# Accumulation flags of the transposed-row fill of psPre in the source-fetch stage

A Trainium2 kernel in raw Bass, reviewed for correctness before it was run.

## The reference

~~~python
import numpy as np
import jax
import jax.numpy as jnp
def _softmax(x, axis=-1):
    return jax.nn.softmax(x, axis=axis)
def _gelu(x):
    return jax.nn.gelu(x, approximate=True)
def _silu(x):
    return jax.nn.silu(x)
def _sigmoid(x):
    return jax.nn.sigmoid(x)
def _layernorm(x, axis=-1, eps=1e-05):
    m = jnp.mean(x, axis=axis, keepdims=True)
    v = jnp.var(x, axis=axis, keepdims=True)
    return (x - m) / jnp.sqrt(v + eps)
def _scatter_add(tgt, idx, src, axis=0):
    return tgt.at[idx].add(src)
def _segment_sum(src, seg, n):
    return jax.ops.segment_sum(src, seg, n)
kernel_name = 'mk_gnn_resnorm_d1_gnn_r32_a23689'
def setup_inputs(seed: int=0):
    np.random.seed(seed)
    _w = jnp.asarray
    def _rec_inputs():
        import jax
        import jax.numpy as jnp
        _gk = jax.random.key(seed)
        x = -0.0005121 + 1.001 * jax.random.normal(jax.random.fold_in(_gk, 1), (3125, 64), jnp.float32)
        _s = jax.random.randint(jax.random.fold_in(_gk, 2), (50000,), 0, 3125, jnp.int32)
        _d = jax.random.randint(jax.random.fold_in(_gk, 3), (50000,), 0, 3125, jnp.int32)
        _loop = jnp.arange(3125, dtype=jnp.int32)
        src = jnp.concatenate([_s, _d, _loop])
        dst = jnp.concatenate([_d, _s, _loop])
        _o = jnp.argsort(dst, stable=True)
        src = src[_o]
        dst = dst[_o]
        edge_weight1 = jax.random.uniform(jax.random.fold_in(_gk, 12), (103125, 1), jnp.float32, 0.0, 0.999999)
        return (x, src, dst, edge_weight1)
    x, src, dst, edge_weight1 = _rec_inputs()
    def _L0_gnn_setup():
        import jax, jax.numpy as jnp
        import numpy as np
        N_NODES = 50000
        N_EDGES = 25000
        NODE_NF = 64
        HIDDEN_NF = 128
        def _linear_params(key, fan_in, fan_out):
            kw, kb = jax.random.split(key)
            bound = 1.0 / np.sqrt(fan_in)
            W = jax.random.uniform(kw, (fan_in, fan_out), minval=-bound, maxval=bound, dtype=jnp.float32)
            b = jax.random.uniform(kb, (fan_out,), minval=-bound, maxval=bound, dtype=jnp.float32)
            return (W, b)
        key = jax.random.key(seed)
        ks = jax.random.split(key, 8)
        h = jax.random.normal(ks[0], (N_NODES, NODE_NF), dtype=jnp.float32)
        row = jax.random.randint(ks[1], (N_EDGES,), 0, N_NODES)
        col = jax.random.randint(ks[2], (N_EDGES,), 0, N_NODES)
        dist = jax.random.uniform(ks[3], (N_EDGES, 1), dtype=jnp.float32)
        eW1, eb1 = _linear_params(ks[4], 2 * NODE_NF + 1, HIDDEN_NF)
        eW2, eb2 = _linear_params(ks[5], HIDDEN_NF, HIDDEN_NF)
        nW1, nb1 = _linear_params(ks[6], HIDDEN_NF + NODE_NF, HIDDEN_NF)
        nW2, nb2 = _linear_params(ks[7], HIDDEN_NF, NODE_NF)
        return {'h': h, 'row': row, 'col': col, 'dist': dist, 'eW1': eW1, 'eb1': eb1, 'eW2': eW2, 'eb2': eb2, 'nW1': nW1, 'nb1': nb1, 'nW2': nW2, 'nb2': nb2}
    _L0_gnn_all = _L0_gnn_setup()
    _L0_gnn_in = {k: v for k, v in _L0_gnn_all.items() if k in ('eW1', 'eb1', 'eW2', 'eb2', 'nW1', 'nb1', 'nW2', 'nb2')}
    del _L0_gnn_all
    return {'x': x, 'src': src, 'dst': dst, 'edge_weight1': edge_weight1, 'L0_gnn_eW1': _L0_gnn_in['eW1'], 'L0_gnn_eb1': _L0_gnn_in['eb1'], 'L0_gnn_eW2': _L0_gnn_in['eW2'], 'L0_gnn_eb2': _L0_gnn_in['eb2'], 'L0_gnn_nW1': _L0_gnn_in['nW1'], 'L0_gnn_nb1': _L0_gnn_in['nb1'], 'L0_gnn_nW2': _L0_gnn_in['nW2'], 'L0_gnn_nb2': _L0_gnn_in['nb2']}
def reference(x, src, dst, edge_weight1, L0_gnn_eW1, L0_gnn_eb1, L0_gnn_eW2, L0_gnn_eb2, L0_gnn_nW1, L0_gnn_nb1, L0_gnn_nW2, L0_gnn_nb2):
    import jax
    import jax.numpy as jnp
    def _L0_gnn_ref(h, row, col, dist, eW1, eb1, eW2, eb2, nW1, nb1, nW2, nb2):
        import jax, jax.numpy as jnp
        import numpy as np
        N_NODES = 50000
        N_EDGES = 25000
        NODE_NF = 64
        HIDDEN_NF = 128
        def _linear_params(key, fan_in, fan_out):
            kw, kb = jax.random.split(key)
            bound = 1.0 / np.sqrt(fan_in)
            W = jax.random.uniform(kw, (fan_in, fan_out), minval=-bound, maxval=bound, dtype=jnp.float32)
            b = jax.random.uniform(kb, (fan_out,), minval=-bound, maxval=bound, dtype=jnp.float32)
            return (W, b)
        edge_in = jnp.concatenate([h[row], h[col], dist], axis=1)
        e = jax.nn.silu(edge_in @ eW1 + eb1)
        e = jax.nn.silu(e @ eW2 + eb2)
        agg = jax.ops.segment_sum(e, row, num_segments=h.shape[0])
        node_in = jnp.concatenate([h, agg], axis=1)
        out = jax.nn.silu(node_in @ nW1 + nb1) @ nW2 + nb2
        return out
    x = _layernorm(x + _L0_gnn_ref(x, src, dst, edge_weight1, L0_gnn_eW1, L0_gnn_eb1, L0_gnn_eW2, L0_gnn_eb2, L0_gnn_nW1, L0_gnn_nb1, L0_gnn_nW2, L0_gnn_nb2), axis=-1)
    return x
_drawn_inputs = setup_inputs
def setup_inputs(seed=0):
    import zlib
    import numpy as np
    out = dict(_drawn_inputs(seed))
    spreads = {}
    factors = {'edge_weight1': 28.347, 'L0_gnn_nb1': 4.079}
    for name, (base, spread) in spreads.items():
        noise = np.random.default_rng([zlib.crc32(name.encode()), seed]).standard_normal(out[name].shape)
        drawn = base * np.exp(spread * noise) if base else spread * noise
        out[name] = jnp.asarray(drawn.astype(out[name].dtype))
    for name, factor in factors.items():
        out[name] = (out[name] * factor).astype(out[name].dtype)
    return out
~~~

## The kernel before

This version gave wrong values:

~~~text
output 0 (3125, 64): relative error 3.685e-01 (under 2e-2 is asked for); farthest at (137, 54): 1.369261622428894 for -0.5227351188659668
~~~

~~~python
import concourse.bass as bass
from concourse import mybir
from concourse.alu_op_type import AluOpType as ALU
from contextlib import ExitStack
F32, I32 = mybir.dt.float32, mybir.dt.int32
BF16, I16 = mybir.dt.bfloat16, mybir.dt.int16
ACT = mybir.ActivationFunctionType
AX = mybir.AxisListType
PARTS = 3
JT = 4
def bass_gnn_resnorm(nc, x, src, dst, weight, eW1, eb1, eW2, eb2, nW1, nb1, nW2, nb2, out):
    N, D = x.shape
    E = src.shape[0]
    H = eW2.shape[0]
    P = 128
    CH = JT * P
    NBK = -(-N // P)
    NB1 = NBK + 1
    C = -(-E // (CH * PARTS))
    C += C % 2
    NC = PARTS * C
    T = NC * JT
    LAG = C + 4
    RW = H + 1
    FULL, REST = E // P, E % P
    G7 = -(-T // P)
    GL = G7 - 1
    BG = 512 // C
    BGS = [(b, min(b + BG, NB1)) for b in range(0, NB1, BG)]
    NG = [(b, min(b + 4, NBK)) for b in range(0, NBK, 4)]
    NLAST = N - (NBK - 1) * P
    rows_hbm = nc.dram_tensor("rows_hbm", [NC * CH, RW], F32).ap()
    dst_hbm = nc.dram_tensor("dst_hbm", [T, P], I16).ap()
    ctx = ExitStack()
    with ctx:
        def sb(name, shape, dt):
            return ctx.enter_context(nc.sbuf_tensor(name, shape, dt))
        def sem(name):
            return ctx.enter_context(nc.semaphore(name))
        src_e = sb("src_e", [P, T], F32)
        w_e = sb("w_e", [P, T], F32)
        pos_i = sb("pos_i", [P, T], I32)
        lo_i = sb("lo_i", [1, 2, NC], I32)
        items_i = sb("items_i", [1, 2, NC + 1], I32)
        ident = sb("ident", [P, P], F32)
        ident16 = sb("ident16", [P, P], BF16)
        upper = sb("upper", [P, P], BF16)
        ones16 = sb("ones16", [P, P], BF16)
        node_f = sb("node_f", [P, NBK * P], F32)
        node16 = sb("node16", [P, NBK * P], I16)
        node_p = sb("node_p", [P, NBK], F32)
        w1c = sb("w1c", [P, H], F32)
        wP = sb("wP", [D, H], F32)
        wQ = sb("wQ", [D, H], F32)
        w2 = sb("w2", [H, H], F32)
        nwx = sb("nwx", [D, H], F32)
        nwa = sb("nwa", [H, H], F32)
        nw2 = sb("nw2", [H, D], F32)
        nb1_c = sb("nb1_c", [H, 1], F32)
        nb2_r = sb("nb2_r", [P, D], F32)
        bias3 = sb("bias3", [3, 2, JT, H], BF16)
        sel = sb("sel", [3, 3], F32)
        idle = sb("idle", [1, 3], I32)
        xs = sb("xs", [P, NBK, D], F32)
        xT = sb("xT", [D, NBK * P], F32)
        P3 = sb("P3", [P, NBK, 3, H], BF16)
        Q3 = sb("Q3", [P, NBK, 3, H], BF16)
        early_ctx = ExitStack()
        def early(name, shape, dt):
            return early_ctx.enter_context(nc.sbuf_tensor(name, shape, dt))
        src_nat = early("src_nat", [P, G7, P], I32)
        dst_nat = early("dst_nat", [P, G7, P], I32)
        w_nat = early("w_nat", [P, G7, P], F32)
        blk_i = early("blk_i", [P, G7, P], I32)
        srcf_nat = early("srcf_nat", [P, G7, P], F32)
        blkf_nat = early("blkf_nat", [P, G7, P], F32)
        dst16 = early("dst16", [P, G7, P], I16)
        blk_e = early("blk_e", [P, PARTS, JT, C], BF16)
        hot = early("hot", [P, 2, NB1, JT, C], BF16)
        rank = early("rank", [P, NB1, C], F32)
        count = early("count", [P, NB1, C], F32)
        zeros = early("zeros", [P, NB1 * C], F32)
        upto = early("upto", [P, NB1, C], F32)
        before = early("before", [P, NB1, C], F32)
        posf = early("posf", [P, PARTS, JT, C], F32)
        mm_nat = early("mm_nat", [P, 2, G7], F32)
        lo_f = early("lo_f", [1, 2, NC], F32)
        hi_f = early("hi_f", [1, 2, NC], F32)
        num_f = early("num_f", [1, 2, NC], F32)
        items_f = early("items_f", [1, 2, NC], F32)
        edge0 = early("edge0", [1, NC], F32)
        edge1 = early("edge1", [1, NC], F32)
        past = early("past", [1, C, NBK], F32)
        bias = early("bias", [3, 2, H], F32)
        bias_hi = early("bias_hi", [3, 2, H], BF16)
        bias_r1 = early("bias_r1", [3, 2, H], F32)
        bias_mid = early("bias_mid", [3, 2, H], BF16)
        bias_r2 = early("bias_r2", [3, 2, H], F32)
        bias_sel = early("bias_sel", [3, 2, H], F32)
        rest = early("rest", [P, 4, H], F32)
        early_ctx.close()
        aggT = sb("aggT", [H, NBK * P], F32)
        dst_b = sb("dst_b", [P, 2, CH], I16)
        hot_d = sb("hot_d", [P, 2 * CH], BF16)
        rows = sb("rows", [P, 2, JT, RW], F32)
        sorted_in = sb("sorted_in", [P, 2, JT, RW], F32)
        src_k = sb("src_k", [P, 2, JT], F32)
        hot_s = sb("hot_s", [P, 2 * CH], BF16)
        hotT_s = sb("hotT_s", [P, 2 * CH], BF16)
        hot_f = sb("hot_f", [P, 2 * CH], F32)
        e1T = sb("e1T", [H, 2, CH], F32)
        e2 = sb("e2", [P, 2, JT, H], F32)
        hid = sb("hid", [H, 2, CH], F32)
        y = sb("y", [P, NBK, D], F32)
        sq = sb("sq", [P, NBK, D], F32)
        mean = sb("mean", [P, NBK], F32)
        var = sb("var", [P, NBK], F32)
        std = sb("std", [P, NBK], F32)
        rstd = sb("rstd", [P, NBK], F32)
        where = sb("where", [P, 2, JT], I32)
        ps = ctx.enter_context(nc.psum_tensor("ps", [P, 8, 512], F32))
        psR = [ps[:, q, :] for q in (0, 1)]
        psT = ps[:, 2, :].bitcast(BF16)
        psPre = [ps[:, q, :] for q in (3, 4)]
        psE = [ps[:, q, :] for q in (5, 6)]
        psAgg = ps[:, 7, :]
        s_src, s_dst, s_w, s_par, s_x = sem("s_src"), sem("s_dst"), sem("s_w"), sem("s_par"), sem("s_x")
        pads_set, consts_set, tri_set = sem("pads_set"), sem("consts_set"), sem("tri_set")
        dv = sem("dv")
        edges_f, edges_T, edges_out = sem("edges_f"), sem("edges_T"), sem("edges_out")
        x_T, x_T_out = sem("x_T"), sem("x_T_out")
        pq_made, pq_split, pq_hi, pq_r1 = sem("pq_made"), sem("pq_split"), sem("pq_hi"), sem("pq_r1")
        pq_mid = sem("pq_mid")
        hot_made, ranked, rank_read = sem("hot_made"), sem("ranked"), sem("rank_read")
        counted, count_read = sem("counted"), sem("count_read")
        mm_made, mm_rows = sem("mm_made"), sem("mm_rows")
        dst16_made, dst16_out = sem("dst16_made"), sem("dst16_out")
        tables = sem("tables")
        dst_in = [sem("dst_in0"), sem("dst_in1")]
        hot_d_made, dst_fetched, rows_made = sem("hot_d_made"), sem("dst_fetched"), sem("rows_made")
        scattered = [sem("scattered0"), sem("scattered1")]
        rows_in = [sem("rows_in0"), sem("rows_in1")]
        rows_turned, src_taken = sem("rows_turned"), sem("src_taken")
        hot_s_made, hot_turned, hotT_made = sem("hot_s_made"), sem("hot_turned"), sem("hotT_made")
        src_fetched, e1_made, h2_made, e2_made = sem("src_fetched"), sem("e1_made"), sem("h2_made"), sem("e2_made")
        hot_f_made, summed, agg_added = sem("hot_f_made"), sem("summed"), sem("agg_added")
        node_h, node_s, node_o, node_y = sem("node_h"), sem("node_s"), sem("node_o"), sem("node_y")
        var_made, std_made, y_made, s_out = sem("var_made"), sem("std_made"), sem("y_made"), sem("s_out")
        bias_made, chunk_begun = sem("bias_made"), sem("chunk_begun")
        block = ctx.enter_context(nc.Block())
        def items_of(eng, c, which):
            first = eng.value_load(items_i[0:1, which, bass.ds(c, 1)], min_val=0, max_val=NC * NBK)
            last = eng.value_load(items_i[0:1, which, bass.ds(c + 1, 1)], min_val=1, max_val=NC * NBK)
            lo = eng.value_load(lo_i[0:1, which, bass.ds(c, 1)], min_val=0, max_val=NBK - 1)
            return first, last, lo
        def item_loop(eng, items):
            first, last, lo = items
            with eng.Fori(first, last) as g:
                yield g, (lo + g - first).with_bounds(min_val=0, max_val=NBK - 1)
        FREE = 2
        def was_done(k):
            return k + 1
        def is_done(k):
            return k + 1 + FREE
        def run_steps(eng, step):
            for q in (0, 1):
                step(q, q, None, 0, None, None)
            with eng.Fori(1, LAG // 2) as i:
                for q in (0, 1):
                    step(q, 2 * i + q, None, i, None, None)
            for q in (0, 1):
                step(q, LAG + q, q, LAG // 2, 0, "first" if q == 0 else "second")
            with eng.Fori(LAG // 2 + 1, NC // 2) as i:
                for q in (0, 1):
                    step(q, 2 * i + q, 2 * i + q - LAG, i, i - LAG // 2, "all")
            with eng.Fori((NC - LAG) // 2, NC // 2) as i:
                for q in (0, 1):
                    step(q, None, 2 * i + q, None, i, "all")
            for q in (0, 1):
                step(q, None, NC + q, None, NC // 2, "last but one" if q == 0 else "last")
        FETCHES = ("first", "second", "all")
        SECOND = ("second", "all", "last but one")
        SUMS = ("all", "last but one", "last")
        @block.sync
        def _(sp):
            def edges(nat, flat, s):
                sp.dma_start(nat[:, 0:GL, :], flat[0:GL * P * P].rearrange("(g p e) -> p g e", p=P, e=P)).then_inc(s, 16)
                sp.dma_start(nat[0:FULL - GL * P, GL, :],
                             flat[GL * P * P:FULL * P].rearrange("(p e) -> p e", e=P)).then_inc(s, 16)
                sp.dma_start(nat[FULL - GL * P:FULL - GL * P + 1, GL, 0:REST],
                             flat[FULL * P:E].rearrange("(p e) -> p e", p=1)).then_inc(s, 16)
            sp.wait_ge(pads_set, 1)
            edges(dst_nat, dst, s_dst)
            edges(src_nat, src, s_src)
            edges(w_nat, weight.rearrange("e o -> (e o)"), s_w)
            sp.wait_ge(dst16_made, 1)
            sp.dma_start(dst_hbm[0:GL * P, :].rearrange("(g p) e -> p g e", p=P), dst16[:, 0:GL, :]).then_inc(dst16_out, 16)
            sp.dma_start(dst_hbm[GL * P:T, :], dst16[0:T - GL * P, GL, :]).then_inc(dst16_out, 16)
            sp.wait_ge(dst16_out, 32)
            sp.wait_ge(tables, 1)
            def load_dst(q, a):
                if not isinstance(a, int):
                    sp.wait_ge(rows_made, was_done(a))
                sp.dma_start(dst_b[:, q, :], dst_hbm[bass.ds(a * JT, JT), :].rearrange("(o j) e -> o (j e)", o=1)
                             .broadcast_to([P, CH])).then_inc(dst_in[q], 16)
            def load_sorted(q, b, ready):
                if not isinstance(b, int):
                    free = sp.snap(was_done(b))
                    if not isinstance(ready, int):
                        ready = sp.snap(ready)
                    sp.wait_ge(rows_turned, free)
                    sp.wait_ge(src_taken, free)
                for s in scattered:
                    sp.wait_ge(s, ready)
                sp.dma_start(sorted_in[:, q, :, :],
                             rows_hbm[bass.ds(b * CH, CH), :].rearrange("(j p) f -> p j f", p=P)).then_inc(rows_in[q], 16)
            PER = 16 * JT
            for q in (0, 1):
                load_dst(q, q)
            with sp.Fori(1, LAG // 2) as i:
                for q in (0, 1):
                    load_dst(q, 2 * i + q)
            for q in (0, 1):
                sp.wait_ge(rows_made, was_done(LAG + q))
                load_dst(q, LAG + q)
                load_sorted(q, q, PER * (C // 2))
            with sp.Fori(LAG // 2 + 1, NC // 2) as i:
                for q in (0, 1):
                    load_dst(q, 2 * i + q)
                    load_sorted(q, 2 * i + q - LAG, PER * (i - (LAG - C) // 2))
            with sp.Fori(NC // 2, NC // 2 + (LAG - C) // 2) as i:
                for q in (0, 1):
                    load_sorted(q, 2 * i + q - LAG, PER * (i - (LAG - C) // 2))
            with sp.Fori((NC - C) // 2, NC // 2) as i:
                for q in (0, 1):
                    load_sorted(q, 2 * i + q, PER * (NC // 2))
            sp.wait_ge(y_made, 1)
            sp.dma_start(out[0:(NBK - 1) * P, :].rearrange("(b p) f -> p b f", p=P), y[:, 0:NBK - 1, :]).then_inc(s_out, 16)
            sp.dma_start(out[(NBK - 1) * P:N, :], y[0:NLAST, NBK - 1, :]).then_inc(s_out, 16)
            sp.wait_ge(s_out, 32)
        @block.gpsimd
        def _(pool):
            G = nc.gpsimd
            G.memset(src_nat[:, GL, :], NBK * P)
            G.memset(dst_nat[:, GL, :], N - 1)
            G.memset(w_nat[:, GL, :], 0.0).then_inc(pads_set, 1)
            G.memset(xs[:, NBK - 1, :], 0.0).then_inc(pads_set, 1)
            G.memset(ident[:], 0.0)
            G.memset(upper[:], 1.0)
            G.memset(sel[:], 0.0).then_inc(tri_set, 1)
            pool.wait_ge(tri_set, 1)
            G.affine_select(out=ident[:], in_=ident[:], compare_op=ALU.not_equal, fill=1.0, base=0,
                            pattern=[[-1, P]], channel_multiplier=1)
            G.affine_select(out=sel[:], in_=sel[:], compare_op=ALU.not_equal, fill=1.0, base=0,
                            pattern=[[-1, 3]], channel_multiplier=1)
            G.affine_select(out=upper[:], in_=upper[:], compare_op=ALU.is_gt, fill=0.0, base=0,
                            pattern=[[1, P]], channel_multiplier=-1)
            for to, pattern, base, up in ((node_f, [[1, NBK * P]], 0, 0), (node16, [[1, NBK * P]], 0, 0),
                                          (node_p, [[P, NBK]], 0, 1), (edge0, [[CH, NC]], 0, 0),
                                          (edge1, [[CH, NC]], CH - 1, 0)):
                G.iota(to[:], pattern, base=base, channel_multiplier=up, allow_small_or_imprecise_dtypes=True)
            G.memset(idle[:], 0)
            G.memset(ones16[:], 1.0).then_inc(consts_set, 1)
            pool.wait_ge(consts_set, 1)
            with pool.Fori(0, NC // 2) as i:
                for q in (0, 1):
                    pool.wait_ge(rows_made, is_done(2 * i + q))
                    G.tensor_tensor(idle[:, 1 + q:2 + q], idle[:, 0:1], idle[:, 0:1], ALU.add).then_inc(chunk_begun, 1)
                    for j in range(JT):
                        G.indirect_dma_start(
                            rows_hbm[:, :], bass.IndirectOffsetOnAxis(ap=where[:, q, j:j + 1], axis=0),
                            rows[:, q, j, :], None).then_inc(scattered[q], 16)
        @block.scalar
        def _(act):
            S = nc.scalar
            act.dma_start(xs[:, 0:NBK - 1, :], x[0:(NBK - 1) * P, :].rearrange("(b p) f -> p b f", p=P)).then_inc(s_x, 16)
            act.wait_ge(pads_set, 2)
            act.dma_start(xs[0:NLAST, NBK - 1, :], x[(NBK - 1) * P:N, :]).then_inc(s_x, 16)
            for to, frm in ((wP[:], eW1[0:D, :]), (wQ[:], eW1[D:2 * D, :]), (w2[:], eW2[:, :]),
                            (nwx[:], nW1[H * 0:D, :]), (nwa[:], nW1[D:D + H, :]), (nw2[:], nW2[:, :]),
                            (nb1_c[:], nb1.rearrange("(p o) -> p o", o=1)),
                            (w1c[:], eW1[2 * D:2 * D + 1, :].broadcast_to([P, H])),
                            (nb2_r[:], nb2.rearrange("(o f) -> o f", o=1).broadcast_to([P, D])),
                            (bias[:, 0, :], eb1.rearrange("(o f) -> o f", o=1).broadcast_to([3, H])),
                            (bias[:, 1, :], eb2.rearrange("(o f) -> o f", o=1).broadcast_to([3, H]))):
                act.dma_start(to, frm).then_inc(s_par, 16)
            for s in (e1_made, e2_made, hotT_made):
                act.sem_inc(s, FREE)
            act.wait_ge(tables, 1)
            def step(q, b, kind):
                if kind in FETCHES:
                    items = items_of(act, b, 1)
                    for g, _ in item_loop(act, items):
                        half = bass.ds((g % 2) * CH, CH)
                        act.wait_ge(hot_turned, is_done(g))
                        act.wait_ge(src_fetched, was_done(g))
                        S.activation(hotT_s[:, half], psT[:, half], ACT.Copy).then_inc(hotT_made, 1)
                    act.wait_ge(src_fetched, items[1] + FREE)
                    act.wait_ge(h2_made, was_done(b))
                    S.activation(e1T[:, q, :], psPre[q], ACT.Silu).then_inc(e1_made, 1)
                if kind in SECOND:
                    c = b - 1
                    act.wait_ge(h2_made, is_done(c))
                    if kind != "second":
                        before_c = act.value_load(items_i[0:1, 1, bass.ds(c - 1, 1)], min_val=0, max_val=NC * NBK)
                        act.wait_ge(summed, before_c + FREE)
                    S.activation(e2[:, 1 - q, :, :].rearrange("p j f -> p (j f)"), psE[1 - q], ACT.Silu).then_inc(e2_made, 1)
            for q in (0, 1):
                step(q, q, "first" if q == 0 else "second")
            with act.Fori(1, NC // 2) as i:
                for q in (0, 1):
                    step(q, 2 * i + q, "all")
            step(0, NC, "last but one")
            for n, (b0, b1) in enumerate(NG):
                act.wait_ge(node_h, n + 1)
                if n >= 2:
                    act.wait_ge(node_o, n - 1)
                S.activation(hid[:, n % 2, 0:(b1 - b0) * P], psPre[n % 2][:, 0:(b1 - b0) * P], ACT.Silu,
                             bias=nb1_c[:, 0:1]).then_inc(node_s, 1)
            act.wait_ge(var_made, 1)
            S.activation(std[:], var[:], ACT.Sqrt).then_inc(std_made, 1)
        @block.vector
        def _(dve):
            V = nc.vector
            chain = [0]
            def link(ins):
                chain[0] += 1
                ins.then_inc(dv, 1)
                dve.wait_ge(dv, chain[0])
            for s in (rows_made, src_taken):
                dve.sem_inc(s, FREE)
            V.memset(zeros[:], 0.0)
            link(V.memset(items_i[:], 0))
            dve.wait_ge(s_dst, 48)
            V.tensor_copy(dst16[:], dst_nat[:]).then_inc(dst16_made, 1)
            link(V.tensor_scalar(blk_i[:], dst_nat[:], 7, None, ALU.arith_shift_right))
            V.tensor_reduce(mm_nat[:, 0, :], blk_i[:], AX.X, ALU.min)
            V.tensor_reduce(mm_nat[:, 1, :], blk_i[:], AX.X, ALU.max).then_inc(mm_made, 1)
            dve.wait_ge(s_src, 48)
            V.tensor_copy(srcf_nat[:], src_nat[:])
            dve.wait_ge(mm_made, 1)
            link(V.tensor_scalar(blk_i[:], src_nat[:], 7, None, ALU.arith_shift_right))
            V.tensor_copy(blkf_nat[:], blk_i[:]).then_inc(edges_f, 1)
            for n, to in enumerate((src_e, w_e, None)):
                dve.wait_ge(edges_T, n + 1)
                got = ps[:, 2 * n:2 * n + 2, :].rearrange("p a b -> p (a b)")[:, 0:T]
                if to is not None:
                    V.tensor_copy(to[:], got).then_inc(edges_out, 1)
                else:
                    for k in range(PARTS):
                        ins = V.tensor_copy(blk_e[:, k].rearrange("p j c -> p c j"),
                                            got[:, k * C * JT:(k + 1) * C * JT].rearrange("p (c j) -> p c j", j=JT))
                    ins.then_inc(edges_out, 1)
            dve.wait_ge(edges_out, 3)
            def make_hot(k):
                for b in range(NB1):
                    ins = V.tensor_scalar(hot[:, k % 2, b, :, :], blk_e[:, k], float(b), None, ALU.is_equal)
                ins.then_inc(hot_made, 1)
            make_hot(0)
            make_hot(1)
            dve.wait_ge(s_par, 16 * 11)
            dve.wait_ge(consts_set, 1)
            link(V.tensor_copy(bias_hi[:], bias[:]))
            link(V.tensor_tensor(bias_r1[:], bias[:], bias_hi[:], ALU.subtract))
            link(V.tensor_copy(bias_mid[:], bias_r1[:]))
            link(V.tensor_tensor(bias_r2[:], bias_r1[:], bias_mid[:], ALU.subtract))
            link(V.tensor_scalar(bias_sel[:], bias_hi[:], sel[:, 0:1], None, ALU.mult))
            link(V.scalar_tensor_tensor(bias_sel[:], bias_mid[:], sel[:, 1:2], bias_sel[:], ALU.mult, ALU.add))
            link(V.scalar_tensor_tensor(bias_sel[:], bias_r2[:], sel[:, 2:3], bias_sel[:], ALU.mult, ALU.add))
            for j in range(JT):
                V.tensor_copy(bias3[:, :, j, :], bias_sel[:])
            V.tensor_copy(ident16[:], ident[:]).then_inc(bias_made, 1)
            for n, (b0, b1) in enumerate(NG):
                dve.wait_ge(x_T, n + 1)
                V.tensor_copy(xT[:, b0 * P:b1 * P], ps[0:D, 6 + n % 2, 0:(b1 - b0) * P]).then_inc(x_T_out, 1)
            n = 0
            for W3 in (Q3, P3):
                for b0, b1 in NG:
                    k = b1 - b0
                    got = ps[:, 6 + n % 2, 0:k * H].rearrange("p (b f) -> p b f", b=k)
                    dve.wait_ge(pq_made, n + 1)
                    link(V.tensor_copy(W3[:, b0:b1, 0, :], got))
                    link(V.tensor_tensor(rest[:, 0:k, :], got, W3[:, b0:b1, 0, :], ALU.subtract))
                    link(V.tensor_copy(W3[:, b0:b1, 1, :], rest[:, 0:k, :]))
                    V.tensor_tensor(W3[:, b0:b1, 2, :], rest[:, 0:k, :], W3[:, b0:b1, 1, :], ALU.subtract).then_inc(pq_split, 1)
                    n += 1
                    dve.wait_ge(pq_split, n)
            turn = 0
            for k in range(PARTS):
                for b0, b1 in BGS:
                    dve.wait_ge(ranked, turn + 1)
                    V.tensor_copy(count[:, b0:b1, :].rearrange("p b c -> p (b c)"),
                                  ps[:, turn % 6, 0:(b1 - b0) * C]).then_inc(rank_read, 1)
                    turn += 1
                dve.wait_ge(rank_read, turn)
                link(V.tensor_tensor_scan(upto[:].rearrange("p b c -> p (b c)"), count[:].rearrange("p b c -> p (b c)"),
                                          zeros[:], float(k * C * CH), ALU.add, ALU.add))
                link(V.tensor_tensor(before[:], upto[:], count[:], ALU.subtract))
                for j in range(JT):
                    for b0, b1 in BGS:
                        dve.wait_ge(ranked, turn + 1)
                        got = ps[:, turn % 6, 0:(b1 - b0) * C].rearrange("p (b c) -> p b c", b=b1 - b0)
                        V.tensor_tensor(rank[:, b0:b1, :], got, before[:, b0:b1, :], ALU.add).then_inc(rank_read, 1)
                        turn += 1
                    dve.wait_ge(rank_read, turn)
                    link(V.tensor_tensor(rank[:], rank[:], hot[:, k % 2, :, j, :], ALU.mult))
                    link(V.tensor_reduce(posf[:, k, j, :], rank[:].rearrange("p b c -> p c b"), AX.X, ALU.add))
                V.tensor_copy(pos_i[:, k * C * JT:(k + 1) * C * JT].rearrange("p (c j) -> p j c", j=JT), posf[:, k, :, :])
                if k + 2 < PARTS:
                    make_hot(k + 2)
                ends = upto[0:1, 0:NBK, C - 1].unsqueeze(1).broadcast_to([1, C, NBK])
                for edge, to in ((edge0, lo_f), (edge1, hi_f)):
                    link(V.tensor_tensor(past[:, 0:C, :], ends,
                                         edge[:, k * C:(k + 1) * C].unsqueeze(2).broadcast_to([1, C, NBK]), ALU.is_le))
                    link(V.tensor_reduce(to[:, 1, k * C:(k + 1) * C], past[:, 0:C, :], AX.X, ALU.add))
            dve.wait_ge(mm_rows, 1)
            for m, (to, op) in enumerate(((lo_f, ALU.min), (hi_f, ALU.max))):
                got = ps[0:1, 2 * m:2 * m + 2, :].rearrange("p a b -> p (a b)")[:, 0:T]
                ins = V.tensor_reduce(to[:, 0, :], got.rearrange("p (c j) -> p c j", j=JT), AX.X, op)
            link(ins)
            V.tensor_scalar(lo_f[:], lo_f[:], float(NBK - 1), None, ALU.min)
            link(V.tensor_scalar(hi_f[:], hi_f[:], float(NBK - 1), None, ALU.min))
            link(V.scalar_tensor_tensor(num_f[:], hi_f[:], 1.0, lo_f[:], ALU.add, ALU.subtract))
            for which in (0, 1):
                ins = V.tensor_tensor_scan(items_f[:, which, :], num_f[:, which, :], zeros[0:1, 0:NC], 0.0, ALU.add, ALU.add)
            link(ins)
            V.tensor_copy(items_i[:, :, 1:NC + 1], items_f[:])
            V.tensor_copy(lo_i[:], lo_f[:]).then_inc(tables, 1)
            dve.wait_ge(tables, 1)
            def hot_rows(a, i, q):
                items = items_of(dve, a, 0)
                for g, b in item_loop(dve, items):
                    dve.wait_ge(dst_in[q], 16 * (i + 1))
                    dve.wait_ge(dst_fetched, was_done(g))
                    V.tensor_scalar(hot_d[:, bass.ds((g % 2) * CH, CH)], dst_b[:, q, :],
                                    node_p[:, bass.ds(b, 1)], None, ALU.is_equal).then_inc(hot_d_made, 1)
                return items[1]
            def finish_rows(a, i, q, items_end):
                dve.wait_ge(dst_fetched, items_end + FREE)
                if not (isinstance(i, int) and i == 0):
                    dve.wait_ge(chunk_begun, a - 1)
                    dve.wait_ge(scattered[q], 16 * JT * i)
                for j in range(JT):
                    V.scalar_tensor_tensor(rows[:, q, j, 0:H], w1c[:], w_e[:, bass.ds(a * JT + j, 1)],
                                           psR[q][:, j * H:(j + 1) * H], ALU.mult, ALU.add)
                V.tensor_copy(rows[:, q, :, H], src_e[:, bass.ds(a * JT, JT)])
                V.tensor_copy(where[:, q, :], pos_i[:, bass.ds(a * JT, JT)]).then_inc(rows_made, 1)
            def hot_sorted(b, ib, q):
                items = items_of(dve, b, 1)
                dve.wait_ge(rows_in[q], 16 * (ib + 1))
                V.tensor_copy(src_k[:, q, :], sorted_in[:, q, :, H]).then_inc(src_taken, 1)
                for g, blk in item_loop(dve, items):
                    dve.wait_ge(src_taken, is_done(b))
                    dve.wait_ge(hot_turned, was_done(g))
                    for j in range(JT):
                        ins = V.tensor_scalar(hot_s[:, bass.ds((g % 2) * CH + j * P, P)], node16[:, bass.ds(blk * P, P)],
                                              src_k[:, q, j:j + 1], None, ALU.is_equal)
                    ins.then_inc(hot_s_made, 1)
            def sum_nodes(c, q):
                for g, blk in item_loop(dve, items_of(dve, c, 1)):
                    dve.wait_ge(summed, was_done(g))
                    for j in range(JT):
                        ins = V.tensor_scalar(hot_f[:, bass.ds((g % 2) * CH + j * P, P)], node_f[:, bass.ds(blk * P, P)],
                                              src_k[:, q, j:j + 1], None, ALU.is_equal)
                    ins.then_inc(hot_f_made, 1)
                    dve.wait_ge(summed, is_done(g))
                    dve.wait_ge(agg_added, g + FREE)
                    V.tensor_tensor(aggT[:, bass.ds(blk * P, P)], aggT[:, bass.ds(blk * P, P)],
                                    psAgg[:, bass.ds((g % 2) * P, P)], ALU.add).then_inc(agg_added, 1)
            def step(q, a, b, i, ib, kind):
                if a is not None:
                    items_end = hot_rows(a, i, q)
                if kind in SUMS:
                    sum_nodes(b - 2, q)
                if kind in FETCHES:
                    hot_sorted(b, ib, q)
                if a is not None:
                    finish_rows(a, i, q, items_end)
            V.memset(aggT[:], 0.0).then_inc(agg_added, FREE)
            run_steps(dve, step)
            for n, (b0, b1) in enumerate(NG):
                dve.wait_ge(node_o, n + 1)
                V.tensor_tensor(y[:, b0:b1, :], psE[n % 2][:, 0:(b1 - b0) * D].rearrange("p (b f) -> p b f", f=D),
                                xs[:, b0:b1, :], ALU.add).then_inc(node_y, 1)
            dve.wait_ge(node_y, len(NG))
            link(V.tensor_tensor(y[:], y[:], nb2_r[:].unsqueeze(1).broadcast_to([P, NBK, D]), ALU.add))
            link(V.tensor_reduce(mean[:], y[:], AX.X, ALU.add))
            link(V.tensor_scalar(mean[:], mean[:], 1.0 / D, None, ALU.mult))
            link(V.tensor_tensor(y[:], y[:], mean[:].unsqueeze(2).broadcast_to([P, NBK, D]), ALU.subtract))
            link(V.tensor_tensor(sq[:], y[:], y[:], ALU.mult))
            link(V.tensor_reduce(var[:], sq[:], AX.X, ALU.add))
            V.tensor_scalar(var[:], var[:], 1.0 / D, 1e-5, ALU.mult, ALU.add).then_inc(var_made, 1)
            dve.wait_ge(std_made, 1)
            link(V.reciprocal(rstd[:], std[:]))
            V.tensor_tensor(y[:], y[:], rstd[:].unsqueeze(2).broadcast_to([P, NBK, D]), ALU.mult).then_inc(y_made, 1)
        @block.tensor
        def _(pe):
            M = nc.tensor
            for s in (dst_fetched, rows_turned, hot_turned, src_fetched, h2_made, summed):
                pe.sem_inc(s, FREE)
            pe.wait_ge(consts_set, 1)
            pe.wait_ge(edges_f, 1)
            pe.wait_ge(s_w, 48)
            for n, nat in enumerate((srcf_nat, w_nat, blkf_nat)):
                for g in range(G7):
                    k = min(P, T - g * P)
                    ins = M.transpose(ps[:, 2 * n + g // 4, (g % 4) * P:(g % 4) * P + k], nat[0:k, g, :], ident[0:k, 0:k])
                ins.then_inc(edges_T, 1)
            pe.wait_ge(s_x, 32)
            for n, (b0, b1) in enumerate(NG):
                if n >= 2:
                    pe.wait_ge(x_T_out, n - 1)
                for b in range(b0, b1):
                    ins = M.transpose(ps[0:D, 6 + n % 2, (b - b0) * P:(b - b0 + 1) * P], xs[:, b, :], ident[:])
                ins.then_inc(x_T, 1)
            pe.wait_ge(x_T_out, len(NG))
            pe.wait_ge(s_par, 16 * 11)
            n = 0
            for w in (wQ, wP):
                for b0, b1 in NG:
                    if n >= 2:
                        pe.wait_ge(pq_split, n - 1)
                    for b in range(b0, b1):
                        ins = M.matmul(ps[:, 6 + n % 2, (b - b0) * H:(b - b0 + 1) * H], xT[:, b * P:(b + 1) * P], w[:],
                                       start=True, stop=True)
                    ins.then_inc(pq_made, 1)
                    n += 1
            turn = 0
            for k in range(PARTS):
                pe.wait_ge(hot_made, k + 1)
                for j in (None, *range(JT)):
                    for b0, b1 in BGS:
                        if turn >= 6:
                            pe.wait_ge(rank_read, turn - 5)
                        terms = [(ones16, m) for m in range(JT if j is None else j)]
                        if j is not None:
                            terms.append((upper, j))
                        for m, (w, jj) in enumerate(terms):
                            ins = M.matmul(ps[:, turn % 6, 0:(b1 - b0) * C], w[:], hot[:, k % 2, b0:b1, jj, :],
                                           start=(m == 0), stop=(m == len(terms) - 1))
                        ins.then_inc(ranked, 1)
                        turn += 1
            pe.wait_ge(rank_read, turn)
            pe.wait_ge(mm_made, 1)
            for m in (0, 1):
                for g in range(G7):
                    ins = M.matmul(ps[0:1, 2 * m + g // 4, (g % 4) * P:(g % 4 + 1) * P], mm_nat[:, m, g:g + 1], ident[:],
                                   start=True, stop=True)
            ins.then_inc(mm_rows, 1)
            pe.wait_ge(tables, 1)
            pe.wait_ge(bias_made, 1)
            pe.wait_ge(pq_split, 2 * len(NG))
            def fetch_dst(a, q):
                items = items_of(pe, a, 0)
                pe.wait_ge(rows_made, was_done(a))
                M.matmul(psR[q], ones16[0:3, :], bias3[:, 0].rearrange("p j f -> p (j f)"), start=True, stop=True)
                for g, b in item_loop(pe, items):
                    pe.wait_ge(hot_d_made, g + 1)
                    for j in range(JT):
                        for part in range(3):
                            ins = M.matmul(psR[q][:, j * H:(j + 1) * H], hot_d[:, bass.ds((g % 2) * CH + j * P, P)],
                                           Q3[:, bass.ds(b, 1), part, :].rearrange("p o f -> p (o f)"),
                                           start=False, stop=True, skip_group_check=True)
                    ins.then_inc(dst_fetched, 1)
            def sums(c, q):
                items = items_of(pe, c, 1)
                for g, b in item_loop(pe, items):
                    pe.wait_ge(e2_made, is_done(c))
                    pe.wait_ge(hot_f_made, g + 1)
                    pe.wait_ge(agg_added, was_done(g))
                    for j in range(JT):
                        ins = M.matmul(psAgg[:, bass.ds((g % 2) * P, P)], e2[:, q, j, :],
                                       hot_f[:, bass.ds((g % 2) * CH + j * P, P)], start=(j == 0), stop=(j == JT - 1))
                    ins.then_inc(summed, 1)
            def fetch_src(b, ib, q):
                items = items_of(pe, b, 1)
                pe.wait_ge(rows_in[q], 16 * (ib + 1))
                pe.wait_ge(e1_made, was_done(b))
                for j in range(JT):
                    ins = M.matmul(psPre[q][:, j * P:(j + 1) * P], sorted_in[:, q, j, 0:H], ident[:], start=True, stop=True)
                ins.then_inc(rows_turned, 1)
                for g, blk in item_loop(pe, items):
                    half = (g % 2) * CH
                    pe.wait_ge(hot_s_made, g + 1)
                    pe.wait_ge(hotT_made, was_done(g))
                    for j in range(JT):
                        ins = M.transpose(psT[:, bass.ds(half + j * P, P)], hot_s[:, bass.ds(half + j * P, P)], ident16[:])
                    ins.then_inc(hot_turned, 1)
                    pe.wait_ge(hotT_made, is_done(g))
                    for part in range(3):
                        ins = M.matmul(psPre[q], P3[:, bass.ds(blk, 1), part, :].rearrange("p o f -> p (o f)"),
                                       hotT_s[:, bass.ds(half, CH)], start=False, stop=True, skip_group_check=True)
                    ins.then_inc(src_fetched, 1)
            def second_layer(c, q):
                pe.wait_ge(e2_made, was_done(c))
                M.matmul(psE[q], ones16[0:3, :], bias3[:, 1].rearrange("p j f -> p (j f)"), start=True, stop=True)
                pe.wait_ge(e1_made, is_done(c))
                for j in range(JT):
                    ins = M.matmul(psE[q][:, j * H:(j + 1) * H], e1T[:, q, j * P:(j + 1) * P], w2[:],
                                   start=False, stop=True, skip_group_check=True)
                ins.then_inc(h2_made, 1)
            def step(q, a, b, i, ib, kind):
                if a is not None:
                    fetch_dst(a, q)
                if kind in SUMS:
                    sums(b - 2, q)
                if kind in FETCHES:
                    fetch_src(b, ib, q)
                if kind in SECOND:
                    second_layer(b - 1, 1 - q)
            run_steps(pe, step)
            total = pe.value_load(items_i[0:1, 1, NC:NC + 1], min_val=1, max_val=NC * NBK)
            pe.wait_ge(agg_added, total + FREE)
            pe.wait_ge(e2_made, NC + FREE)
            for n, (b0, b1) in enumerate(NG):
                if n >= 2:
                    pe.wait_ge(node_s, n - 1)
                cols = (b1 - b0) * P
                M.matmul(psPre[n % 2][:, 0:cols], nwx[:], xT[:, b0 * P:b1 * P], start=True, stop=False)
                M.matmul(psPre[n % 2][:, 0:cols], nwa[:], aggT[:, b0 * P:b1 * P], start=False, stop=True).then_inc(node_h, 1)
                pe.wait_ge(node_s, n + 1)
                if n >= 2:
                    pe.wait_ge(node_y, n - 1)
                for b in range(b0, b1):
                    ins = M.matmul(psE[n % 2][:, (b - b0) * D:(b - b0 + 1) * D], hid[:, n % 2, (b - b0) * P:(b - b0 + 1) * P],
                                   nw2[:], start=True, stop=True)
                ins.then_inc(node_o, 1)
_INS = ["x", "src", "dst", "edge_weight1", "L0_gnn_eW1", "L0_gnn_eb1", "L0_gnn_eW2", "L0_gnn_eb2",
        "L0_gnn_nW1", "L0_gnn_nb1", "L0_gnn_nW2", "L0_gnn_nb2"]
def kernel(**inputs):
    import numpy as np
    import concourse.bacc as bacc
    from concourse.bass_utils import run_bass_kernel_spmd
    nc = bacc.Bacc("TRN2", target_bir_lowering=False, num_devices=1)
    arrays, args = {}, []
    for name in _INS:
        a = np.ascontiguousarray(inputs[name])
        arrays[f"in_{name}"] = a
        args.append(nc.dram_tensor(f"in_{name}", a.shape, mybir.dt.from_np(a.dtype), kind="ExternalInput").ap())
    out = nc.dram_tensor("out_0", inputs["x"].shape, mybir.dt.float32, kind="ExternalOutput").ap()
    bass_gnn_resnorm(nc, *args, out)
    result = run_bass_kernel_spmd(nc, [arrays], core_ids=[0])
    return result.results[0]["out_0"]
~~~

## The change

The source-fetch stage turns four 128-edge slabs of sorted rows into one PSUM bank by multiplying with the identity, then adds the three bf16 parts of the source-node projection on top through one-hot matmuls. The change treats the four slabs and the later one-hot products as one accumulation group over the bank. Only the first slab opens the group; the other three slabs and the projection parts follow without reopening it. The group check is skipped for these slabs, as it already is for the later adds.

~~~diff
--- before.py
+++ after.py
@@ -576,9 +576,10 @@
                 items = items_of(pe, b, 1)
                 pe.wait_ge(rows_in[q], 16 * (ib + 1))
                 pe.wait_ge(e1_made, was_done(b))
                 for j in range(JT):
-                    ins = M.matmul(psPre[q][:, j * P:(j + 1) * P], sorted_in[:, q, j, 0:H], ident[:], start=True, stop=True)
+                    ins = M.matmul(psPre[q][:, j * P:(j + 1) * P], sorted_in[:, q, j, 0:H], ident[:],
+                                   start=(j == 0), stop=True, skip_group_check=True)
                 ins.then_inc(rows_turned, 1)
                 for g, blk in item_loop(pe, items):
                     half = (g % 2) * CH
                     pe.wait_ge(hot_s_made, g + 1)
~~~

## The check

The check is the build for the chip, then a run in the instruction-level simulator with its race detector on. The run must end, and the outputs must be finite and agree with the reference within bounds. The ways it can end:

A. it passes
B. a data race: two accesses to the same memory (SBUF, PSUM or DRAM) that nothing orders, a PSUM bank conflict among them
C. a semaphore race: a wait that different increments can meet, or an increment or clear that is not ordered with a wait and can change what the wait sees
D. deadlock or hang: instructions wait on each other for ever, whether the build finds the cycle, the simulator stops, or the run times out
E. NaN or inf turns up in an output or on the way
F. wrong values: finite, but they differ from the reference by more than the check allows
G. a read of memory that was never written or still holds another tile's data, or an access out of bounds
H. the build refuses the kernel: no space, an operand or instruction that the hardware rules do not allow, or a check of the builder such as low-precision accumulation
I. the chip stops the program with an error

## The review, before the run

**Changed lines, PSUM bits.** `psPre[q]` is one whole 2 KiB bank (3 or 4), and slab j fills columns 128j to 128j+127. The Trainium skill's PSUM page says that a starting matmul clears the written-bits of the whole bank on the quadrants it writes, and that a non-starting one overwrites where the bit is clear.

- Before the change, four starts left bits set only on columns 384–511. The first `P3` part then overwrote columns 0–383, dropping `Q[dst] + w*w1c + eb1` for three quarters of the edges.
- Now j=0 clears all 512 columns. Slabs 1–3 find clear bits, overwrite and set them. All three `P3` parts then find set bits and add.
- The output has 128 partitions, so every quadrant is covered on each chunk.

**Does that explain the old error alone?** Weights reach 28.3 and `w1c` has bound 0.088, so the lost term dominates e1's input. A rough variance estimate gives about 0.3 relative error after the layernorm, close to the reported 0.3685. A wrong permutation or wrong aggregation index would probably sit nearer 1.

**Uninitialised PSUM.** Columns 476–511 of bank 3 may have no earlier write: ranks use at most 7·68 = 476 columns, and the transposes and `mm_rows` use 384. Slab 3 now reaches them with start=False. Their bits are clear after j=0, so the old bytes are not added. This is the place that deserves the least trust.

**Ordering on psPre.**
- PE waits `e1_made, was_done(b)` = b+1. Two are pre-credited, so chunk b−2 has been read by ACT.
- ACT reads only after `src_fetched, items[1] + FREE`.
- No other matmul touches that bank between the slabs and the last `P3` part. The transposes go to bank 2, `second_layer` to banks 5 and 6, `sums` to bank 7.
- `rows_turned` still increments once per chunk, on the last slab, so `load_sorted` counts do not change.

**Other accumulation groups.**
- `psR` and `psE` open with one full-bank bias matmul and then add.
- `psAgg` restarts one half only after the other half's group has finished. DVE issues `hot_f` for g+1 after the add of g, so there is no bank collision.
- Rank groups have their own bank per turn, with `rank_read, turn - 5`.
- In the node phase one full-width start is followed by one add.
- `pq`, the node output and `mm_rows` use starts per slice but never accumulate afterwards.

**Search for a second value fault.** Sizes: NBK=25, NB1=26, C=68, NC=204, T=816, LAG=72.
- `upper` is strictly p' < p, so ranks are exclusive. `before` adds the part's base k·C·CH. Positions reach 104447, exact in fp32, and form a permutation that includes the 1323 pads, so every row of `rows_hbm` is written.
- Pads have src 3200 and match no node in 0–3199.
- On the sorted side, `lo` and `hi` count block ends at or below a chunk's first and last position, clamped to 24.
- Readiness: at a pair index i, scatters below chunk 2i−4 are required. b ≥ 68k gives 2i−4 ≥ 68k+68, the whole part.
- Weight slices match the reference: `wP` for src, `wQ` for dst, aggregation by src, `nwx` then `nwa`.
- `sum_nodes(b - 2, q)` uses `src_k` before `hot_sorted(b)` replaces it: DVE issues it first and waits `summed, is_done(g)` on each item before it goes on.
- The tail steps cover sums 202 and 203 and second layer 203.
- Three bf16 parts hold P, Q and the biases nearly to fp32, far within 2e-2.

**Races, semaphores, hang.** The earlier version ran to the comparison with the same waits, loops and addresses. The change alters only flags, so none of these orderings moves. The slot reuse after `early_ctx.close()` is gated by `tables`, and dst16 is drained by `dst16_out, 32`.

**Build.** start=False with `skip_group_check=True` is already accepted on this bank for the `P3` matmuls. Shapes and dtypes do not change.

Chances: A 0.92, B 0.01, C 0.01, D 0.01, E 0.01, F 0.03, G 0.005, H 0.004, I 0.001.

Forecast: A

## The result

The version passed the check.

## Why

The version holds because each chunk now opens `psPre[q]` exactly once, and every later write to the bank adds to live sums or fills columns whose bits are clear.

**The flag.** The four slabs write columns 0–127, 128–255, 256–383 and 384–511 of one 2 KiB bank, over all 128 partitions. The Trainium skill's page "PSUM — Partial Sum Buffer" states that a starting matmul clears the bits of the whole bank on the quadrants it writes, and that a non-starting one overwrites where the bit is clear and adds where it is set.
- With `start=(j == 0)`, slab 0 clears 512 columns and sets its own 128. Slabs 1 to 3 overwrite their clear columns and set them. All three `P3` parts of every item then add.
- With `start=True` on every slab, slab 3 cleared the bits of columns 0–383. The first `P3` part of the chunk's first item overwrote those columns, and later parts and items added to that. The source term survived, but 384 of 512 edges lost the turned row, which holds the destination term, the weight term and the bias.

The two runs decide this. They differ only in that flag and in `skip_group_check=True`. One had relative error 3.685e-01 with finite values, and the other is within the 2e-2 that is asked for. So the flag was enough to explain the failure.

**Reuse of the bank.** Chunk b uses the bank that chunk b−2 used. PE waits `pe.wait_ge(e1_made, was_done(b))`, that is b+1. ACT credits `FREE` = 2 at the start, so the wait needs b−1 activations, which are those of chunks 0 to b−2. Slab 0 therefore clears the bank only after ACT has read it. In the step before, `second_layer` for chunk b−2 already waits `pe.wait_ge(e1_made, is_done(c))`, which is also b+1, so from chunk 2 on this order does not hang on the one wait alone.

**No stranger in the group.** Between slab 0 and the last `P3` part, PE writes only `psT` in bank 2 besides this bank. `second_layer` writes banks 5 and 6, and `sums` writes bank 7. A foreign start in the same bank would clear the group's bits on the quadrants it writes.

**Unwritten columns.** In bank 3 the rank matmuls reach at most 7·68 = 476 columns, so slab 3 may be the first writer of columns 476–511. Its flag is not a start, but slab 0 has cleared those bits, so it overwrites. With start=False on all four slabs, every chunk from the third on would add to the sums of chunk b−2 (not run).

**Counts.** `ins.then_inc(rows_turned, 1)` still stands on slab 3, once per chunk, so `load_sorted` sees the same values as before.

**Not settled.** The error of the passing run is not printed, so the margin under 2e-2 is unknown. The size 0.3685 has not been derived from the lost term.

## On a chip

No run on a chip is shown. The flag pattern rests on the Trainium skill's PSUM page, which gives the whole-bank, per-quadrant clearing as measured on trn2, and these outputs cover all four quadrants. The orderings between engines rest on the code and on this one simulator run, and a pass there does not show how they behave under the chip's own timing.

## The review in hindsight

The forecast was right. The deciding step was "Now j=0 clears all 512 columns. Slabs 1–3 find clear bits, overwrite and set them", set beside the old sequence in which the last start left bits only on columns 384–511. The review also looked for a second value fault with real sizes (C=68, NC=204, LAG=72), which a one-flag repair of a failing kernel needs. It further noted that the change moves no wait, loop or address.

One flaw is real. "A rough variance estimate gives about 0.3 relative error" is given without its working, and "would probably sit nearer 1" for other faults is a guess. Neither can be checked from the text. The case stands on the bit trace and the search for a second fault, and the match with 0.3685 adds little.

## What to carry to other kernels

When several matmuls fill separate columns of one PSUM bank on the same quadrants and a later non-starting matmul adds over all of them, only the first fill may start. Each further start clears the bits of its neighbours, and the later add turns into an overwrite with finite, wrong sums and, where the group check is skipped as for the adds here, no error. Where a kernel gives each slice its own start, check that nothing later adds to a slice whose bits another slice's start has cleared. When a repair drops starts, check that the remaining one covers every quadrant and comes after the last reader of the bank.
